# A change to a kernel

A Trainium2 kernel in raw Bass. Each change is traced through the code before it is run; then its result is given, and at the end why.

## The inputs

From the reference program:

~~~python
kernel_name = 'mk_gnn_preln_d1_gnn_r8_da88e5'
~~~

The reference program's inputs, by name, type and shape:

~~~text
x: float32 [12500, 128]
src: int32 [412500]
dst: int32 [412500]
edge_attr_64: float32 [412500, 64]
L0_gnn_Wn: float32 [128, 128]
L0_gnn_bn: float32 [128]
L0_gnn_Wq: float32 [128, 128]
L0_gnn_bq: float32 [128]
L0_gnn_Wk: float32 [128, 128]
L0_gnn_bk: float32 [128]
L0_gnn_Wv: float32 [128, 128]
L0_gnn_bv: float32 [128]
L0_gnn_We: float32 [64, 128]
L0_gnn_be: float32 [128]
L0_gnn_A1: float32 [384, 128]
L0_gnn_b1: float32 [128]
L0_gnn_A2: float32 [128, 8]
L0_gnn_b2: float32 [8]
L0_gnn_gamma: float32 [128]
L0_gnn_beta: float32 [128]
~~~

## The kernel

This version passes the check below. Parts that the changes do not touch are left out, as marked.

~~~python
from collections import namedtuple
from contextlib import ExitStack
import concourse.bass as bass
from concourse import mybir
P = 128
PER = 8
GE = P * PER
UNROLL = 4
COPIES = 4
HALF = PER // 2
WIN = 64
EPS = 1e-5
# ... lines 13 to 23 left out
START = 76
# ... lines 25 to 59 left out
Scores = namedtuple("Scores", "inside units first u_total u_rows q_bits lo_b onehot low mid raised kept ps_lo ps_z ps_s ps_sum u_in "
# ... lines 61 to 70 left out
def known(s):
    return isinstance(s, int)
def at_least(s, n):
    return (not known(s)) or s >= n
# ... lines 75 to 79 left out
def gnn_layer(nc, x, src, dst, edge, Wn, bn, Wq, bq, Wk, bk, Wv, bv, We, be, A1, b1, A2, b2,
# ... lines 81 to 118 left out
    with ExitStack() as ctx:
# ... lines 120 to 125 left out
        ident = sb("ident", [P, P])
# ... lines 127 to 139 left out
        win = sb("win", [P, UNROLL, 2 * D])
# ... lines 141 to 157 left out
        with ExitStack() as st:
# ... lines 159 to 235 left out
            with nc.Block() as block:
                @block.gpsimd
                def _(pool):
                    nc.gpsimd.memset(dgroup[:, CH - 1, :], 0).then_inc(made, 1)
                    nc.gpsimd.memset(eps[:], EPS).then_inc(made, 1)
                    nc.gpsimd.memset(ident[:], 0.0).then_inc(made, 1)
# ... lines 242 to 246 left out
                    nc.gpsimd.memset(win[:], 0.0).then_inc(made, 1)
# ... lines 248 to 253 left out
                    nc.gpsimd.affine_select(out=ident[:], in_=ident[:], compare_op=ALU.not_equal, fill=1.0,
# ... lines 255 to 278 left out
                    def add_bias(s, u):
# ... lines 280 to 282 left out
                        if at_least(s, 2):
# ... lines 284 to 350 left out
                def _(pe):
                    pe.wait_ge(made, N_MADE)
                    pe.wait_ge(w_in, 16 * FIRST_LOADS)
                    pe.transpose(ps_w[:, 0, 0:P], wq[:], ident[:])
                    pe.transpose(ps_w[:, 0, P:2 * P], wk[:], ident[:])
                    pe.transpose(ps_w[:, 0, 2 * P:2 * P + DE], we[:], ident[0:DE, 0:DE]).then_inc(w_turned, 1)
# ... lines 357 to 365 left out
                    def turn(s, u):
                        pe.wait_ge(xn_ready, s + 1)
                        if at_least(s, 2):
                            pe.wait_ge(hT_ready, s - 1)
                        for k in range(tiles(s)):
                            last = pe.transpose(ps_t[:, u % 2, k * P:(k + 1) * P], xn[:, u % 2, k, :], ident[:])
                        last.then_inc(turned, 1)
                    def project(s, u):
# ... lines 374 to 376 left out
                        for k in range(tiles(s)):
                            if at_least(s, 1) and k < ON_DVE:
                                pe.wait_ge(tab_ready, s * (2 * ON_DVE) - 2 * (ON_DVE - 1 - k))
                            elif at_least(s, 1):
# ... lines 381 to 390 left out
                    for c in range(CH):
                        pe.matmul(ps_w[:, 0, c * P:(c + 1) * P], dmin[:, c:c + 1].to_broadcast([P, P]), ident[:],
                                  start=True, stop=True)
                        last = pe.matmul(ps_w[:, 1, c * P:(c + 1) * P], dspan[:, c:c + 1].to_broadcast([P, P]), ident[:],
# ... lines 395 to 397 left out
                def _(act):
# ... lines 399 to 404 left out
                    def normal(s, u):
                        act.wait_ge(scale_chain, s * 2 + 2)
                        if at_least(s, 2):
# ... lines 408 to 413 left out
                    def relu(s, u):
                        act.wait_ge(turned, s + 1)
                        if at_least(s, 2):
# ... lines 417 to 419 left out
                    def copy_last(s, u):
                        act.wait_ge(m_ready, (s + 1) * NB)
                        if at_least(s, 2):
                            act.wait_ge(pool_tab_ready, (s - 1) * 2)
                        nc.scalar.activation(raw[:, u % 2, :], ps_m[:, NB - 1, :], ACT.Copy).then_inc(raw_ready, 1)
# ... lines 425 to 435 left out
                def _(dve):
# ... lines 437 to 455 left out
                    def add_bias(s, u):
                        if at_least(s, 2):
# ... lines 458 to 470 left out
                    def constants():
# ... lines 472 to 478 left out
                        nc.vector.tensor_copy(ident_b[:], ident[:]).then_inc(ready, 1)
                        nc.vector.tensor_copy(before_b[:], tri_f[:]).then_inc(ready, 1)
                    def weights_of():
# ... lines 482 to 486 left out
                        for u in range(UNROLL):
                            op = nc.vector.tensor_copy(win[0:DE, u, D:2 * D], ps_w[0:DE, 1, 2 * D:3 * D])
# ... lines 489 to 532 left out
        def one_by_one(lo, hi, step):
            for s in range(lo, hi):
                step(s, s % UNROLL)
        def looped(eng, lo, hi, step):
            assert lo % UNROLL == 0 and (hi - lo) % UNROLL == 0
            with eng.Fori(0, (hi - lo) // UNROLL) as i:
                for k in range(UNROLL):
                    step(i * UNROLL + (lo + k), k)
        LOOPS_END = UNROLL * (LAST // UNROLL)
        def group_steps(eng, step):
            one_by_one(0, UNROLL, step)
            looped(eng, UNROLL, LOOPS_END, step)
            one_by_one(LOOPS_END, NG, step)
# ... lines 546 to 604 left out
        def make_z(pe, o, i, k):
            g, n = i * o.units + k, o.ps_z.shape[1]
# ... lines 607 to 610 left out
            for c in range(UNIT):
                pe.matmul(o.ps_z[:, k % n, c, :], o.u_rows[:, k % r, c, 1:U0], ident[:], is_transpose=True,
                          start=(c == 0), stop=False, skip_group_check=True)
            pe.wait_ge(o.one_ready, g + 1)
            for m in range(BITS):
                last = pe.matmul(o.ps_z[:, k % n, :, :].rearrange("p c e -> p (c e)"), o.q_bits[:, k % r, m * D:(m + 1) * D],
# ... lines 617 to 664 left out
        def scale_z(act, o, i, k):
# ... lines 666 to 669 left out
            nc.scalar.activation(o.low[:, k % n, :, :], o.ps_z[:, k % o.ps_z.shape[1], :, :], ACT.Copy, scale=SLOPE
# ... lines 671 to 686 left out
        def leaky_z(dve, o, i, k):
# ... lines 688 to 691 left out
            nc.vector.tensor_tensor(o.mid[:, k % n, :, :], o.low[:, k % o.low.shape[1], :, :], o.ps_z[:, k % o.ps_z.shape[1], :, :], ALU.max
                                    ).then_inc(o.mid_ready, 1)
        with ExitStack() as st:
# ... lines 695 to 710 left out
            edges = tmp("edges", [P, UNROLL, PER, P])
            mixed = tmp("mixed", [P, 2, PER, P])
            hot = tmp("hot", [P, 2, PER, NBK], BF16)
            twos = tmp("twos", [P, HALF, NBK], BF16)
# ... lines 715 to 723 left out
            ps_e = psum("ps_e", [P, HALF, P])
            ps_early = psum("ps_early", [P, 512])
            ps_row = psum("ps_row", [P, 2, 2, 2 * D])
            ps_rank = psum("ps_rank", [P, 512])
            ps_dve = psum("ps_dve", [P, 512])
            ps_ls = psum("ps_ls", [P, 512])
            ps_s0 = ps_ls[:, 2 * P:]
            unit_made = sem("unit_made")
            o = Scores(inside=True, units=BODY, first=0, u_total=INSIDE,
# ... lines 733 to 736 left out
                       ps_lo=ps_ls[:, 0:2 * P].bitcast(BF16).rearrange("p (a c e) -> p a c e", a=1, c=UNIT),
                       ps_z=psum("ps_z0", [P, 1, UNIT, P]), ps_s=ps_s0, ps_sum=ps_s0,
                       u_in=[sem(f"u_in0_{r}") for r in range(RING)],
                       lo_ready=sem("lo_ready0"), lo_spread=unit_made, one_ready=sem("one_ready0"), z_ready=unit_made,
# ... lines 741 to 753 left out
            feats_ready = sem("feats_ready")
            onehot_ready = sem("onehot_ready")
            hot_ready = sem("hot_ready")
            twos_ready = sem("twos_ready")
            fours_ready = sem("fours_ready")
            full_ready = sem("full_ready")
            based = sem("based")
            held_ready = sem("held_ready")
            alike_ready = sem("alike_ready")
            slot_chain = sem("slot_chain")
            slot_ready = sem("slot_ready")
            limit_ready = sem("limit_ready")
            rows_made = sem("rows_made")
            row_done = sem("row_done")
            lo_done = sem("lo_done")
            base_set = sem("base_set")
            pass_seen = sem("pass_seen")
            ok_chain = sem("ok_chain")
            scattered = [sem(f"scattered{u}") for u in range(UNROLL)]
            q_in = [sem(f"q_in{u}") for u in range(UNROLL)]
            q_out = [sem(f"q_out{u}") for u in range(UNROLL)]
            q_top = sem("q_top")
            q_rest = sem("q_rest")
            q_mid = sem("q_mid")
            q_low = sem("q_low")
            early_in = [sem("early_in0"), sem("early_in1")]
            early_ready = sem("early_ready")
            early_spotted = sem("early_spotted")
            early_weighed = sem("early_weighed")
            early_summed = sem("early_summed")
            early_copied = sem("early_copied")
            early_out = sem("early_out")
            bounds = [0, FIRST] + list(range(SEG, NG, SEG)) + [NG]
            NSEG = len(bounds) - 1
            NQ = NT // 2
            STEADY = (QUICK - START) // UNROLL
            LAST_BODY = bodies(o) - 1
            END = units_left(o, LAST_BODY) - 1
            HELD_UP = [START + UNROLL * ((NT // 2 * p - AHEAD) // UNROLL) for p in range(DONE - 1)] + [QUICK + 4 * UNROLL]
            CHECKED = [p for p in range(DONE) if p != MASKED]
            AT_CUT = (CUT - 1 - START) // UNROLL
            LONG = 4 * UNROLL
            LONG_UNITS = LONG * 5 // 2
            FAST = (LOOPS_END - QUICK) // LONG
            FIRST_UNIT = [j * 5 // 2 for j in range(LONG + 1)]
            assert NT * (DONE - 1) - (STEADY * BODY + LONG_UNITS) > 2 * AHEAD
            assert START % UNROLL == 0 and (LOOPS_END - QUICK) % LONG == 0 and NG - LOOPS_END == 3
            assert STEADY * BODY + LONG_UNITS * FAST + 6 == INSIDE and LONG_UNITS % BODY == 0 and QUICK >= START + NT // 2 * (DONE - 2)
# ... lines 802 to 807 stand in the diff
            def early_row(b, q):
                return place_of(q % 2, b)[1]
            def wait_turned(eng, s, b):
                if known(s) and s == 0:
                    eng.wait_ge(begun, b + 1)
                else:
                    eng.wait_ge(rows_made, s * HALF - (HALF - 1 - 2 * b))
            def wait_ranked(eng, s):
                if known(s) and s == 0:
                    eng.wait_ge(begun, 2)
                else:
                    eng.wait_ge(rows_made, s * HALF - 1)
            def staged(u):
                return o.u_rows[:, u, :, :].rearrange("p c f -> p (c f)")[:, 0:2 * D].rearrange("p (t f) -> p t f", t=2)
            def bits_of(u, m):
                return o.q_bits[:, 2 * u:2 * u + 2, m * D:(m + 1) * D]
            def split_here(s, late):
                return (not known(s)) or 0 <= s - PREP - late < NQ
            def steady(eng, first, end, step):
                with eng.Fori(first, end) as i:
                    for j in range(UNROLL):
                        early = (i * UNROLL + (j - FIRST_BODY * UNROLL), i * 2 + (j // 2 - FIRST_BODY * 2), j) if first > FIRST_BODY else None
                        step(i * UNROLL + (START + j), j, [(i, 2 * j), (i, 2 * j + 1)], early)
            def quick(eng, first, end, step):
                with eng.Fori(first, end) as i:
                    for j in range(LONG):
                        units = [unit_of(o, i * (LONG_UNITS // BODY) + STEADY, n) for n in range(FIRST_UNIT[j], FIRST_UNIT[j + 1])]
                        n = QUICK - SUMS + j
                        step(i * LONG + (QUICK + j), j % UNROLL, units, (i * LONG + n, i * (LONG // 2) + n // 2, j % UNROLL))
            def one_body(i, step):
                for j in range(UNROLL):
                    s = i * UNROLL + START + j
                    step(s, j, [(i, 2 * j), (i, 2 * j + 1)], early_at(s))
            def last_body(step):
# ... lines 842 to 847 stand in the diff
                else:
                    steady(eng, 1, FIRST_BODY - 1, step)
                    raise_first()
                    one_body(FIRST_BODY - 1, step)
                one_body(FIRST_BODY, step)
                steady(eng, FIRST_BODY + 1, STEADY, step)
                quick(eng, 0, FAST, step)
                last_body(step)
            with nc.Block() as block:
                @block.sync
                def _(sp):
                    def load_indices(c):
                        g0, g1 = bounds[c], min(bounds[c + 1], FULL)
                        if c:
                            sp.wait_ge(index_in, 32 * c)
                        if c >= 2:
                            sp.wait_ge(index_chain, 4 * (c - 1))
                        for there, here in ((src, src_c), (dst, dst_c)):
                            sp.dma_start(here[:, c % 2, 0:g1 - g0, :], there[g0 * GE:g1 * GE].rearrange("(g p j) -> p g j", p=P, j=PER)
                                         ).then_inc(index_in, 16)
                            if c == NSEG - 1:
                                sp.dma_start(here[:, c % 2, g1 - g0:g1 - g0 + 1, :],
                                             there[TAIL0:E].rearrange("(g p j) -> p g j", p=P, j=PER)).then_inc(index_in, 16)
                    def empty(b, h):
                        sp.dma_start(slots_tab[h][bass.ds(b * CAPS[h] + FILLED[h] * P, TAILS[h] * P), :].rearrange("(p c) f -> p c f", p=P),
                                     no_row[:].to_broadcast([P, TAILS[h], RW])).then_inc(emptied[h], 16)
                    def load_edges(s, u):
                        e0 = group_edges(s)
                        if at_least(s, UNROLL):
                            wait_turned(sp, s - UNROLL, 1)
                            sp.sem_inc(passed, 1)
                        sp.dma_start(edges[:, u, :, 0:DE], edge[bass.ds(e0, GE), :].rearrange("(p j) f -> p j f", p=P)
                                     ).then_inc(edges_in[u], 16)
                    def load_window(s, u):
                        if at_least(s, UNROLL):
                            sp.wait_ge(rows_made, s * HALF - HALF * (UNROLL - 1))
                        sp.sem_inc(passed, 1)
                        row = sp.value_load(base_i[0:1, bass.ds(s, 1)], min_val=0, max_val=N - WIN)
                        sp.dma_start(win[DE:P, u, :], kv_tab[bass.ds(row, WIN), :]).then_inc(win_in[u], 16)
                    def load(s, u):
                        if in_group(s, 0):
                            load_edges(s, u)
                        load_window(s - 1, (u - 1) % UNROLL)
                    def load_q(n, u):
                        if at_least(n, UNROLL):
                            sp.wait_ge(q_low, n - (UNROLL - 1))
                            sp.sem_inc(passed, 1)
                        sp.dma_start(staged(u), nodes_of(q_tab, n * 2, 2)).then_inc(q_in[u], 16)
# ... lines 896 to 929 left out
                    def load_one(t, p):
                        b = 2 * (t - START) - NT * p
                        load_both(t, t % UNROLL, t - START if p < 2 else None, p, NT * p + b, NT * p + b, b, early_at(t))
                    def load_span(p, first, end):
                        b0 = 2 * (first - START) - NT * p
                        n0 = first - SUMS
                        with sp.Fori(0, (end - first) // UNROLL) as i:
                            for j in range(UNROLL):
                                b = i * 8 + (b0 + 2 * j)
                                n = n0 + j
                                load_both(i * UNROLL + (first + j), (first + j) % UNROLL, i * UNROLL + (first - START + j) if p < 2 else None,
# ... lines 941 to 944 left out
                    def load_pass(p):
                        first = START + NT // 2 * p
# ... lines 947 to 986 left out
                    with sp.If(flag):
# ... lines 988 to 993 left out
                        one_by_one(3, 8, load)
                        load_indices(2)
                        looped(sp, 8, PREP, load)
                        load_indices(3)
                        one_by_one(PREP, 20, load_prep)
                        load_indices(4)
                        looped(sp, 20, 32, load_prep)
                        load_indices(5)
                        looped(sp, 32, 44, load_prep)
                        load_indices(6)
                        looped(sp, 44, 56, load_prep)
                        load_indices(7)
                        looped(sp, 56, 60, load_prep)
                        one_by_one(60, 68, load_prep)
                        looped(sp, 68, START, load)
                        for u in range(UNROLL):
                            sp.wait_ge(q_out[u], 16 * ((NQ + UNROLL - 1 - u) // UNROLL))
                        for p in range(DONE - 1):
                            load_pass(p)
                        load_quick()
                        load(NG, NG % UNROLL)
                @block.gpsimd
                def _(pool):
                    def scatter(s, u, h):
                        pool.wait_ge(slot_ready, s + 1)
                        pool.wait_ge(lo_done, s + 1)
                        for k in range(0, HALF, 2):
                            pool.wait_ge(row_done, s * HALF + (k + 2))
                            pool.sem_inc(passed, 1)
                            for j in range(2 * k, 2 * k + 4):
                                pool.indirect_dma_start(slots_tab[h], bass.IndirectOffsetOnAxis(slot_i[:, u, j:j + 1], 0),
                                                        rows[:, u, j, :], None).then_inc(scattered[u], 16)
                    flag = pool.value_load(local_i[0:1, 0:1], min_val=0, max_val=1)
                    with pool.If(flag):
                        nc.gpsimd.memset(rows[:, :, :, 2 * D + 1:RW], 0.0).then_inc(padded, 1)
                        one_by_one(0, UNROLL, lambda s, u: scatter(s, u, 0))
                        looped(pool, UNROLL, EARLY, lambda s, u: scatter(s, u, 0))
                        pool.wait_ge(emptied[0], 16 * NT)
                        looped(pool, EARLY, CUT - 2, lambda s, u: scatter(s, u, 0))
                        pool.wait_ge(emptied[1], 16 * NT)
                        one_by_one(CUT - 2, CUT + 2, lambda s, u: scatter(s, u, 0 if s < CUT else 1))
                        looped(pool, CUT + 2, SPREAD, lambda s, u: scatter(s, u, 1))
                        pool.wait_ge(early_ready, 1)
                        nc.gpsimd.partition_all_reduce(first_top[:, 1:2], first_top[:, 0:1], P, RMAX).then_inc(early_ready, 1)
                        looped(pool, SPREAD, LOOPS_END, lambda s, u: scatter(s, u, 1))
                        one_by_one(LOOPS_END, NG, lambda s, u: scatter(s, u, 1))
                        for u in range(UNROLL):
                            pool.wait_ge(scattered[u], 16 * PER * ((NG + UNROLL - 1 - u) // UNROLL))
                @block.tensor
                def _(pe):
                    def turn_half(s, u, b):
# ... lines 1045 to 1054 stand in the diff
                        if at_least(s, 1):
                            pe.wait_ge(based, s)
                        for j in range(2):
                            pe.matmul(ps_rank[:, 0:NBK], before_b[:], fours[:, u % 2, j, :], start=(j == 0), stop=False,
                                      skip_group_check=True)
                        for j in range(2):
# ... lines 1061 to 1075 stand in the diff
                        make_rows(s, u, 0)
                        make_rows(s, u, 1)
                        turn_half(s + 1, (u + 1) % UNROLL, 1)
# ... lines 1079 to 1099 stand in the diff
                        if has_unit(o, i, k + 1):
                            spread_lo(pe, o, *unit_of(o, i, k + 1))
                        if ended(o, i, k - 2):
                            sum_heads(pe, o, *ended(o, i, k - 2))
                        make_z(pe, o, i, k).then_inc(unit_made, 1)
                    def sum_early(n, b, q):
                        pe.wait_ge(early_spotted, n + 1)
                        pe.wait_ge(early_weighed, n + 1)
                        if q % 2 == 0 and not (known(b) and b == 0):
                            pe.wait_ge(early_copied, b)
                        for c in range(UNIT):
                            last = pe.matmul(ps_early[:, 0:D], early_spot[:, q % 2, c, :], early_v[:, q, c, 0:D],
                                             start=(q % 2 == 0 and c == 0), stop=(q % 2 == 1 and c == UNIT - 1), skip_group_check=True)
                        if q % 2 == 1:
                            last.then_inc(early_summed, 1)
                    def both(s, u, units, early):
                        v, more, late = (u + 1) % UNROLL, in_group(s, 1), len(units) // 2
                        if more:
                            turn_half(s + 1, v, 0)
                        make_rows(s, u, 0)
                        make_rows(s, u, 1)
                        for n in units[:late]:
                            unit(*n)
                        if more:
                            turn_half(s + 1, v, 1)
                            rank(s + 1, v)
                        make_rows(s, u, 2)
                        make_rows(s, u, 3)
                        for n in units[late:]:
                            unit(*n)
                        if early is not None:
                            sum_early(*early)
                    flag = pe.value_load(local_i[0:1, 0:1], min_val=0, max_val=1)
                    with pe.If(flag):
# ... lines 1134 to 1139 stand in the diff
                        spread_lo(pe, o, 0, 0).then_inc(unit_made, 1)
                        both_steps(pe, both)
                        batch_heads(pe, o, LAST_BODY, END).then_inc(unit_made, 1)
                        sum_heads(pe, o, LAST_BODY, END).then_inc(unit_made, 1)
                @block.scalar
# ... lines 1145 to 1151 stand in the diff
                                act.wait_ge(scattered[u], count(s, u, 16 * PER, -UNROLL))
                            act.wait_ge(hot_ready, s + 1)
                            nc.scalar.activation(rows[:, u, :, D], lo_all[:, bass.ds(s, 1), :].rearrange("p a j -> p (a j)"),
                                                 ACT.Copy).then_inc(lo_done, 1)
# ... lines 1156 to 1162 stand in the diff
                    def top_bits(n, u):
                        act.wait_ge(q_in[u], count(n, u, 16))
                        if at_least(n, UNROLL):
                            act.wait_ge(q_out[u], count(n, u, 16, -UNROLL))
                        nc.scalar.activation(bits_of(u, 0), staged(u), ACT.Copy).then_inc(q_top, 1)
                    def step(s, u):
                        copy_rows(s, u, 0)
                        copy_feats(s + 1, (u + 1) % UNROLL, 0)
                        copy_rows(s, u, 1)
                        copy_rows(s, u, 2)
                        copy_feats(s + 1, (u + 1) % UNROLL, 1)
                        copy_rows(s, u, 3)
                    def prep_step(s, u):
                        if split_here(s, 1):
                            middle_bits(s - (PREP + 1), (u - 1) % UNROLL)
                        if split_here(s, 0):
                            top_bits(s - PREP, u)
                        step(s, u)
                    def unit(i, k):
                        scale_z(act, o, i, k)
                        if ended(o, i, k - 1):
                            raise_heads(act, o, *ended(o, i, k - 1))
                    def raise_first():
                        act.wait_ge(early_ready, 2)
                        nc.scalar.mul(first_top[:, 2:3], first_top[:, 1:2], -1.0 / H).then_inc(early_ready, 1)
                        act.wait_ge(early_ready, 3)
                        nc.scalar.activation(early_weight[:], score[:, 0:SOONER * NT * UNIT], ACT.Exp, bias=first_top[:, 2:3], scale=1.0 / H
                                             ).then_inc(early_ready, 1)
                    def weigh_early(n, b, q):
                        if known(n) and n == 0:
                            act.wait_ge(early_ready, 4)
                        act.wait_ge(early_in[q // 2], b // 2 * 32 + 32 if known(b) else (b - q // 2) * 16 + 32)
                        for c in range(UNIT):
                            at = b * UNIT + (q % 2 * (NT * UNIT) + c)
                            op = nc.scalar.activation(early_v[:, q, c, 0:D], early_v[:, q, c, 0:D], ACT.Copy, scale=early_weight[:, bass.ds(at, 1)])
                        op.then_inc(early_weighed, 1)
                    def copy_part(b):
                        act.wait_ge(early_summed, b + 1)
                        if not (known(b) and b == 0):
                            act.wait_ge(early_out, b * 16)
                        nc.scalar.activation(early_part[:], ps_early[:, 0:D], ACT.Copy).then_inc(early_copied, 1)
                    def store_part(b):
                        act.wait_ge(early_copied, b + 1)
                        act.dma_start(part_tab[:, bass.ds(b * D, D)], early_part[:]).then_inc(early_out, 16)
                    def both(s, u, units, early):
                        late = len(units) // 2
                        copy_rows(s, u, 0)
                        if in_group(s, 1):
                            copy_feats(s + 1, (u + 1) % UNROLL, 0)
                        copy_rows(s, u, 1)
                        if early is not None and early[2] % 2 == 0 and not (known(early[1]) and early[1] == 0):
                            copy_part(early[1] - 1)
                        for n in units[:late]:
                            unit(*n)
                        if early is not None:
                            weigh_early(*early)
                        copy_rows(s, u, 2)
                        if in_group(s, 1):
                            copy_feats(s + 1, (u + 1) % UNROLL, 1)
                        copy_rows(s, u, 3)
                        for n in units[late:]:
                            unit(*n)
                        if early is not None and early[2] % 2 == 0 and not (known(early[1]) and early[1] == 0):
                            store_part(early[1] - 1)
                    flag = act.value_load(local_i[0:1, 0:1], min_val=0, max_val=1)
                    with act.If(flag):
# ... lines 1229 to 1240 stand in the diff
                        store_part(NT - 1)
                        act.wait_ge(early_out, 16 * NT)
                @block.vector
                def _(dve):
                    def indices(c):
                        g0, g1 = bounds[c], bounds[c + 1]
                        n = g1 - g0
                        dve.wait_ge(index_in, 32 * (c + 1) if c < NSEG - 1 else 32 * c + 64)
                        first = base_neg[:, g0:g1].rearrange("p (g k) -> p g k", k=1).to_broadcast([P, n, PER])
                        nc.vector.tensor_tensor(rel_all[:, g0:g1, :], dst_c[:, c % 2, 0:n, :], first, ALU.add)
                        nc.vector.tensor_scalar(share[:, 0:n, :], src_c[:, c % 2, 0:n, :], 0.5 - NT / 2, 1.0 / NT, ALU.add, ALU.mult
                                                ).then_inc(index_chain, 1)
                        dve.wait_ge(index_chain, 4 * c + 1)
                        nc.vector.tensor_scalar(share[:, 0:n, :], share[:, 0:n, :], WHOLE, None, ALU.add).then_inc(index_chain, 1)
                        dve.wait_ge(index_chain, 4 * c + 2)
                        nc.vector.tensor_scalar(lo_all[:, g0:g1, :], share[:, 0:n, :], -WHOLE, None, ALU.add).then_inc(index_chain, 1)
                        dve.wait_ge(index_chain, 4 * c + 3)
                        nc.vector.scalar_tensor_tensor(bkt_all[:, g0:g1, :], lo_all[:, g0:g1, :], -float(NT), src_c[:, c % 2, 0:n, :],
                                                       ALU.mult, ALU.add).then_inc(index_chain, 1)
                        dve.wait_ge(index_chain, 4 * c + 4)
                        if c == NSEG - 1:
                            nc.vector.tensor_tensor(bkt_all[:, LAST, :], bkt_all[:, LAST, :], dump[:], ALU.max
                                                    ).then_inc(index_chain, 1)
                            dve.wait_ge(index_chain, 4 * c + 5)
                    def one_hot(s, u):
                        if at_least(s, UNROLL):
                            wait_turned(dve, s - UNROLL, 1)
                        nc.vector.tensor_tensor(edges[:, u, :, DE:P],
                                                iota_p[:, 0:WIN].rearrange("p (a b) -> p a b", a=1).to_broadcast([P, PER, WIN]),
                                                rel_all[:, bass.ds(s, 1), :].rearrange("p a (j o) -> p (a j) o", o=1).to_broadcast([P, PER, WIN]),
                                                ALU.is_equal).then_inc(onehot_ready, 1)
                    def buckets(s):
                        return bkt_all[:, bass.ds(s, 1), :].rearrange("p a j -> p (a j)")
                    def bucket(s, u):
                        if at_least(s, 2):
                            wait_ranked(dve, s - 2)
                        nc.vector.tensor_tensor(hot[:, u % 2, :, :],
                                                iota_p[:, 0:NBK].rearrange("p (a b) -> p a b", a=1).to_broadcast([P, PER, NBK]),
                                                buckets(s).rearrange("p (j o) -> p j o", o=1).to_broadcast([P, PER, NBK]),
                                                ALU.is_equal).then_inc(hot_ready, 1)
                        dve.wait_ge(hot_ready, s + 1)
                        nc.vector.tensor_tensor(twos[:], hot[:, u % 2, 0:HALF, :], hot[:, u % 2, HALF:PER, :], ALU.add).then_inc(twos_ready, 1)
                        dve.wait_ge(twos_ready, s + 1)
                        nc.vector.tensor_tensor(fours[:, u % 2, :, :], twos[:, 0:2, :], twos[:, 2:HALF, :], ALU.add).then_inc(fours_ready, 1)
                    def compare(s):
                        nc.vector.tensor_tensor(alike[:], buckets(s).rearrange("p (j o) -> p j o", o=1).to_broadcast([P, PER, PER]),
                                                buckets(s).rearrange("p (o j) -> p o j", o=1).to_broadcast([P, PER, PER]),
                                                ALU.is_equal).then_inc(alike_ready, 1)
                    def last_free(s):
                        if at_least(s, 1):
# ... lines 1291 to 1293 left out
                    def pick(s, u):
                        wait_ranked(dve, s)
                        if at_least(s, 1):
# ... lines 1297 to 1306 left out
                    def slots(s, u, early, h):
                        if at_least(s, UNROLL):
# ... lines 1309 to 1381 left out
                    def find_first_top():
                        dve.wait_ge(o.scored, (FOUND - START) // UNROLL - 1)
# ... lines 1384 to 1411 left out
                    with dve.If(flag):
# ... lines 1413 to 1420 left out
                        one_by_one(0, UNROLL, early_step)
                        indices(1)
                        looped(dve, UNROLL, PREP, early_step)
                        indices(2)
                        one_by_one(PREP, PREP + UNROLL, prep_step)
                        looped(dve, PREP + UNROLL, 24, prep_step)
                        indices(3)
                        looped(dve, 24, 36, prep_step)
                        indices(4)
                        looped(dve, 36, 48, prep_step)
                        indices(5)
                        looped(dve, 48, 60, prep_step)
                        indices(6)
                        one_by_one(60, 64, prep_step)
                        looped(dve, 64, EARLY, early_step)
                        count_early()
                        check_pass(0)
                        looped(dve, EARLY, START - UNROLL, step)
                        indices(7)
                        one_by_one(START - UNROLL, START, step)
# ... lines 1441 to 1445 left out
                        for p in CHECKED[1:-1]:
                            stops[(HELD_UP[p] - START) // UNROLL] = lambda p=p: check_pass(p)
                        stops[(FOUND - START) // UNROLL] = find_first_top
# ... lines 1449 to 1534 left out
        with ExitStack() as st:
# ... lines 1536 to 1565 left out
            with ExitStack() as ps1:
# ... lines 1567 to 1569 left out
                o = Scores(inside=False, units=LEFT_BODY, first=INSIDE, u_total=NU - INSIDE,
# ... lines 1571 to 1574 left out
                           ps_lo=psum1("ps_lo", [P, 3, UNIT, P]), ps_z=psum1("ps_z", [P, 3, UNIT, P]), ps_s=psum1("ps_s", [P, 512]),
# ... lines 1576 to 1601 left out
        with ExitStack() as st:
# ... lines 1603 to 1616 left out
            with ExitStack() as s1:
# ... lines 1618 to 1621 left out
                edgeT = tmp1("edgeT", [P, 2, HALF, P])
# ... lines 1623 to 1651 left out
            with ExitStack() as ps2:
                sp_z = ps2.enter_context(nc.psum_tensor("sp_z", [P, 2, PER, P], F32))
                sp_e = ps2.enter_context(nc.psum_tensor("sp_e", [P, HALF, P], F32))
# ... lines 1655 to 1685 left out
        with nc.Block() as block:
            @block.sync
            def _(sp):
# ... lines 1689 to 1731 left out
                def load1(s, u):
                    e0 = group_edges(s)
                    if at_least(s, UNROLL):
# ... lines 1735 to 1740 left out
                def load2(s, u):
                    e0 = group_edges(s)
                    if at_least(s, UNROLL):
# ... lines 1744 to 1768 left out
            def _(pool):
# ... lines 1770 to 1784 left out
                def gather1(s, u):
                    pool.wait_ge(s_in[u], count(s, u, 48))
                    if at_least(s, UNROLL):
# ... lines 1788 to 1795 left out
                def gather2(s, u):
                    pool.wait_ge(i_in[u], count(s, u, 32))
                    if at_least(s, UNROLL):
# ... lines 1799 to 1803 left out
                def scatter2(s, u):
                    pool.wait_ge(row_chain, s * 3 + 3)
                    for j in range(PER):
                        if j % HALF == 0:
                            pool.wait_ge(x_copied, s * 2 + (j // HALF + 1))
                        if at_least(s, 1) or j:
# ... lines 1810 to 1841 left out
            def _(pe):
# ... lines 1843 to 1882 left out
                def turn1(s, u):
                    pe.wait_ge(s_in[u], count(s, u, 48))
                    if at_least(s, 1):
                        pe.wait_ge(sl_edgeT, s)
                    for k in range(HALF):
                        last = pe.transpose(sp_e[:, k, :], sl_edges[:, u, 2 * k:2 * k + 2, :].rearrange("p j f -> p (j f)"), ident[:])
                    last.then_inc(sl_turned, 1)
                def z1(s, u):
                    pe.wait_ge(sl_edgeT, s + 1)
                    pe.wait_ge(g_in[u], count(s, u, 32 * PER))
                    if at_least(s, 2):
                        pe.wait_ge(sl_mid_ready, s * 2 - 2)
                    for b in range(2):
                        lo = DE * b
                        pe.matmul(sp_z[:, u % 2, HALF * b:HALF * (b + 1), :].rearrange("p k e -> p (k e)"), w2[lo:lo + DE, :],
                                  edgeT[lo:lo + DE, u % 2, :, :].rearrange("p k e -> p (k e)"),
                                  start=True, stop=False, skip_group_check=True)
                        for k in range(HALF):
                            pe.matmul(sp_z[:, u % 2, HALF * b + k, :], kv_rows[:, u, 2 * k + b, D:2 * D], ident[:],
                                      start=False, stop=False, skip_group_check=True)
                            last = pe.matmul(sp_z[:, u % 2, HALF * b + k, :], sl_q[:, u, 2 * k + b, :], ident[:],
                                             start=False, stop=(k == HALF - 1), skip_group_check=True)
                        last.then_inc(sl_z, 1)
                def heads1(s, u):
                    pe.wait_ge(sl_mid_ready, s * 2 + 2)
                    if at_least(s, 1):
                        pe.wait_ge(sl_scored, s * 3 - 2)
                    for b in range(2):
                        for k in range(HALF):
                            j = 2 * k + b
                            last = pe.matmul(sp_s[:, j * H:(j + 1) * H], sl_mid[:, u % 2, HALF * b + k, :], a2[:], start=True, stop=True)
# ... lines 1914 to 1919 left out
                def spread_src(s, u):
                    pe.wait_ge(src_float, s + 1)
                    for b in range(2):
                        if at_least(s, 1):
                            pe.wait_ge(counted, s * 2 - (1 - b))
                        for j in range(HALF * b, HALF * (b + 1)):
                            last = pe.matmul(sp_src[:, j, :], src_f[:, u, j:j + 1].to_broadcast([P, P]), ident[:], start=True, stop=True)
                        last.then_inc(src_spread, 1)
                def combine(s, u):
                    for b in range(2):
                        pe.wait_ge(same_ready, s * 2 + (b + 1))
                        pe.wait_ge(weighed, s * 2 + (b + 1))
                        if at_least(s, 1):
                            pe.wait_ge(x_copied, s * 2 - (1 - b))
                        for j in range(HALF * b, HALF * (b + 1)):
# ... lines 1935 to 1947 left out
            def _(act):
# ... lines 1949 to 2016 left out
                def copy_edges(s, u):
                    act.wait_ge(sl_turned, s + 1)
                    if at_least(s, 2):
                        act.wait_ge(sl_z, s * 2 - 2)
                    nc.scalar.activation(edgeT[:, u % 2, :, :], sp_e[:], ACT.Copy).then_inc(sl_edgeT, 1)
                def scale1(s, u):
                    for b in range(2):
                        act.wait_ge(sl_z, s * 2 + (b + 1))
                        if at_least(s, 2):
                            act.wait_ge(sl_mid_ready, s * 2 - (3 - b))
                        h0, h1 = HALF * b, HALF * (b + 1)
                        nc.scalar.activation(sl_low[:, u % 2, h0:h1, :], sp_z[:, u % 2, h0:h1, :], ACT.Copy, scale=SLOPE
# ... lines 2029 to 2033 left out
                def prepare2(s, u):
                    act.wait_ge(i_in[u], count(s, u, 32))
                    if at_least(s, UNROLL):
# ... lines 2037 to 2039 left out
                    nc.scalar.activation(src_f[:, u, :], src_i[:, u, :], ACT.Copy).then_inc(src_float, 1)
                    nc.scalar.activation(w_now[:, u, :], sl_weight[:, bass.ds(s * PER, PER)], ACT.Copy).then_inc(w_ready, 1)
                def weigh2(s, u):
                    act.wait_ge(w_ready, s + 1)
                    act.wait_ge(kv_in[u], count(s, u, 16 * PER))
                    for b in range(2):
                        if at_least(s, 2):
                            act.wait_ge(x_made, s * 2 - (3 - b))
                        for j in range(HALF * b, HALF * (b + 1)):
                            op = nc.scalar.activation(w_rows[:, u % 2, j, :], kv_rows[:, u, j, 0:D], ACT.Copy, scale=w_now[:, u, j:j + 1])
                        op.then_inc(weighed, 1)
                def copy_sums(s, u):
                    for b in range(2):
                        act.wait_ge(x_made, s * 2 + (b + 1))
                        if b == 0 and at_least(s, UNROLL):
                            act.wait_ge(added, s * (16 * PER) - 16 * PER * (UNROLL - 1))
                        h0, h1 = HALF * b, HALF * (b + 1)
                        nc.scalar.activation(summed[:, u, h0:h1, :], sp_x[:, h0:h1, :], ACT.Copy).then_inc(x_copied, 1)
# ... lines 2058 to 2083 left out
            def _(dve):
# ... lines 2085 to 2205 left out
                def leaky1(s, u):
                    if at_least(s, 2):
                        dve.wait_ge(sl_s, s - 1)
                    for b in range(2):
                        dve.wait_ge(sl_low_ready, s * 2 + (b + 1))
                        h0, h1 = HALF * b, HALF * (b + 1)
# ... lines 2212 to 2224 left out
                def compare(s, u):
                    for b in range(2):
                        dve.wait_ge(src_spread, s * 2 + (b + 1))
                        if b == 0 and at_least(s, 2):
                            dve.wait_ge(x_made, s * 2 - 2)
                        h0, h1 = HALF * b, HALF * (b + 1)
                        nc.vector.tensor_tensor(same[:, u % 2, h0:h1, :], sp_src[:, h0:h1, :],
                                                src_f[:, u, h0:h1].rearrange("p (j a) -> p j a", a=1).to_broadcast([P, HALF, P]),
# ... lines 2233 to 2237 left out
                    if at_least(s, UNROLL):
# ... lines 2239 to 2308 left out
~~~

## The check

Each version is built for the chip and then run in the instruction-level simulator with its race detector on. The run must end, and the outputs must be finite and agree with the reference within bounds. A version can fail by a data race, a semaphore race, a deadlock, NaN or inf, wrong values, a read of memory that it has not written, or a refusal by the build. The simulator fills memory that was never written with NaN and refuses most reads of bytes that still belong to an earlier tile.

## Change 1, to the kernel above

~~~diff
--- before.py
+++ after.py
@@ -802,6 +802,15 @@
             FIRST_BODY = (SUMS - START) // UNROLL
             assert (SUMS - START) % UNROLL == 0 and SUMS + SOONER * NT == LOOPS_END and SOONER == 2
             assert START + NT // 2 * SOONER + 2 * UNROLL <= FOUND < SPREAD < RAISED < SUMS < QUICK and SPREAD > CUT + 2
+            lead_in = [True]
+            def before_scores(s):
+                return s < START if known(s) else lead_in[0]
+            def turned_bank(s, b):
+                return ps_ls[:].rearrange("p (k e) -> p k e", k=HALF) if b and before_scores(s) else ps_e
+            def row_bank(s, k):
+                if k < 2 or not before_scores(s):
+                    return ps_row[:, k % 2, :, :]
+                return (o.ps_z[:, 0, :, :].rearrange("p c e -> p (c e)") if k == 2 else ps_early[:]).rearrange("p (j f) -> p j f", j=2)
             def early_at(s):
                 n = s - SUMS
                 return (n, n // 2, n % UNROLL) if 0 <= n < SOONER * NT else None
@@ -842,6 +851,7 @@
                 for j in range(3):
                     step(LOOPS_END + j, j, [(LAST_BODY, 2 * j), (LAST_BODY, 2 * j + 1)], None)
             def both_steps(eng, step, raise_first=None):
+                lead_in[0] = False
                 one_body(0, step)
                 if raise_first is None:
                     steady(eng, 1, FIRST_BODY, step)
@@ -1045,10 +1055,13 @@
                         if b == 0:
                             pe.wait_ge(edges_in[u], count(s, u, 16))
                             pe.wait_ge(onehot_ready, s + 1)
-                        if b or at_least(s, 1):
+                        if before_scores(s):
+                            if at_least(s, 1):
+                                pe.wait_ge(feats_ready, s * 2 + (b - 1))
+                        else:
                             pe.wait_ge(feats_ready, s * 2 + b)
                         for k in range(HALF):
-                            last = pe.transpose(ps_e[:, k, :], edges[:, u, b * HALF + k, :], ident[:])
+                            last = pe.transpose(turned_bank(s, b)[:, k, :], edges[:, u, b * HALF + k, :], ident[:])
                         return last
                     def rank(s, u):
                         pe.wait_ge(fours_ready, s + 1)
@@ -1061,15 +1074,22 @@
                             last = pe.matmul(ps_rank[:, NBK:2 * NBK], ones_b[:].to_broadcast([P, P]), fours[:, u % 2, j, :], start=False,
                                              stop=(j == 1), skip_group_check=True)
                         return last
-                    def make_rows(s, u, k):
+                    def make_rows(s, u, k, warm=False):
                         if k == 0:
                             pe.wait_ge(win_in[u], count(s, u, 16))
                         if k % 2 == 0:
                             pe.wait_ge(feats_ready, s * 2 + (k // 2 + 1))
-                        if k >= 2 or at_least(s, 1):
+                        if before_scores(s):
+                            if at_least(s, 1):
+                                pe.wait_ge(row_done, s * HALF + (k - 3))
+                        else:
                             pe.wait_ge(row_done, s * HALF + (k - 1))
+                        bank = row_bank(s, k)
+                        if warm:
+                            for j in range(2 * HALF):
+                                pe.matmul(bank[:, j // 2 % 2, j % 2 * P:(j % 2 + 1) * P], ident[:], ident[:], start=True, stop=True)
                         for j in (2 * k, 2 * k + 1):
-                            last = pe.matmul(ps_row[:, k % 2, j % 2, :], mixed[:, u % 2, j, :], win[:, u, :], start=True, stop=True)
+                            last = pe.matmul(bank[:, j % 2, :], mixed[:, u % 2, j, :], win[:, u, :], start=True, stop=True)
                         last.then_inc(rows_made, 1)
                     def step(s, u):
                         turn_half(s + 1, (u + 1) % UNROLL, 0)
@@ -1079,21 +1099,14 @@
                         rank(s + 1, (u + 1) % UNROLL)
                         make_rows(s, u, 2)
                         make_rows(s, u, 3)
-                    def keep_warm():
-                        for k in range(HALF):
-                            pe.matmul(o.ps_z[:, 0, k, :], ident[:], ident[:], start=True, stop=True)
                     def warm_step(s, u):
                         turn_half(s + 1, (u + 1) % UNROLL, 0)
-                        make_rows(s, u, 0)
+                        make_rows(s, u, 0, True)
                         make_rows(s, u, 1)
-                        keep_warm()
-                        keep_warm()
                         turn_half(s + 1, (u + 1) % UNROLL, 1)
                         rank(s + 1, (u + 1) % UNROLL)
-                        make_rows(s, u, 2)
+                        make_rows(s, u, 2, True)
                         make_rows(s, u, 3)
-                        keep_warm()
-                        keep_warm()
                     def unit(i, k):
                         if ended(o, i, k - 1):
                             batch_heads(pe, o, *ended(o, i, k - 1))
@@ -1134,6 +1147,7 @@
                         turn_half(0, 0, 0).then_inc(begun, 1)
                         turn_half(0, 0, 1)
                         rank(0, 0).then_inc(begun, 1)
+                        lead_in[0] = True
                         one_by_one(0, UNROLL, step)
                         looped(pe, UNROLL, START - UNROLL, warm_step)
                         one_by_one(START - UNROLL, START, step)
@@ -1145,7 +1159,7 @@
                 def _(act):
                     def copy_feats(s, u, b):
                         wait_turned(act, s, b)
-                        nc.scalar.activation(mixed[:, u % 2, HALF * b:HALF * (b + 1), :], ps_e[:], ACT.Copy).then_inc(feats_ready, 1)
+                        nc.scalar.activation(mixed[:, u % 2, HALF * b:HALF * (b + 1), :], turned_bank(s, b)[:, :, :], ACT.Copy).then_inc(feats_ready, 1)
                     def copy_rows(s, u, k):
                         if k == 0:
                             if at_least(s, UNROLL):
@@ -1156,7 +1170,7 @@
                         act.wait_ge(rows_made, s * HALF + (k + 1))
                         nc.scalar.activation(
                             rows[:, u, 2 * k:2 * k + 2, 0:2 * U0].rearrange("p j (a c) -> p j a c", a=2)[:, :, :, 0:D],
-                            ps_row[:, k % 2, :, :].rearrange("p j (a c) -> p j a c", a=2), ACT.Copy).then_inc(row_done, 1)
+                            row_bank(s, k).rearrange("p j (a c) -> p j a c", a=2), ACT.Copy).then_inc(row_done, 1)
                     def middle_bits(n, u):
                         act.wait_ge(q_rest, n + 1)
                         nc.scalar.activation(bits_of(u, 1), staged(u), ACT.Copy).then_inc(q_mid, 1)
@@ -1229,12 +1243,14 @@
                         copy_feats(0, 0, 0)
                         copy_feats(0, 0, 1)
                         act.wait_ge(padded, 1)
+                        lead_in[0] = True
                         one_by_one(0, UNROLL, step)
                         looped(act, UNROLL, PREP, step)
                         one_by_one(PREP, PREP + UNROLL, prep_step)
                         looped(act, PREP + UNROLL, 60, prep_step)
                         one_by_one(60, 64, prep_step)
-                        looped(act, 64, START, step)
+                        looped(act, 64, START - UNROLL, step)
+                        one_by_one(START - UNROLL, START, step)
                         both_steps(act, both, raise_first)
                         raise_heads(act, o, LAST_BODY, END)
                         copy_part(NT - 1)
~~~

### Trace

1. Hunks in order.
   - `lead_in`, `before_scores`, `turned_bank` and `row_bank` are new. They name ps_e, ps_ls, ps_row, ps_z0 and ps_early.
   - `both_steps` sets `lead_in[0] = False`.
   - `turn_half` gets new waits on feats_ready and a bank choice.
   - `make_rows` gets new waits on row_done, a bank choice, and 8 optional identity matmuls.
   - `keep_warm` is removed, and `warm_step` passes `True` for k=0 and k=2.
   - PE and ScalarE set `lead_in[0] = True` before their loops.
   - `copy_feats` and `copy_rows` read through the helpers.
   - ScalarE unrolls steps 72..75 (START = 76).

2. Shapes. `make_z` transposes `u_rows[..., 1:U0]` and accumulates a `D`-column stationary operand into `ps_z`, so D = 128 fits the code. `ps_ls` is [128, 512] fp32, one 2 KiB bank, and splits into 4 x 128. `ps_z0` is [128,1,4,128] with UNIT 4, so `"p c e -> p (c e)"` gives 512, and j=2 gives f=256=2D. `ps_early` is also 512. The warm slices end at 2*128 = 256. Every matmul output stays within one bank. No PSUM tensor is added: e 1, early 1, row 2, rank 1, dve 1, ls 1, z 1 make 8 banks.

3. Do PE and ScalarE choose the same bank for every step?
   - Known s is decided by `s < START`. Symbolic s is decided by `lead_in[0]`.
   - PE: `looped(pe, UNROLL, START - UNROLL, warm_step)` has s up to 71, and its s+1 is up to 72. All are below 76 and the flag is True.
   - Steps 72..75 are known. At s=75, `turn_half(76, ...)` gives ps_e for both halves.
   - ScalarE: its symbolic loops also end at 71, and the split `one_by_one(START - UNROLL, START, step)` makes `copy_feats(76, ..., 1)` known, hence ps_e. Without that split the symbolic 76 would have picked ps_ls; with it the two sides agree.
   - `both_steps` then clears the flag before `steady` and `quick`. The tensor block leaves it False, and the scalar block sets it True again before its own loops. Its earlier `copy_feats(0,0,b)` calls use a known 0.
   - `o` is rebound to the outside Scores only after this Block, as `unit` already needs.

4. Does the PE overwrite a turned bank that ScalarE still reads? feats_ready counts 2s+b+1 after half b of s.
   - s=0: no wait. Half 0 goes to ps_e and half 1 to ps_ls, both fresh. ScalarE waits for `begun` 1, then 2, and 2 comes from `rank(0,0)` after half 1. The Trainium skill's tensor-engine page states that MATMULs start and complete in program order, so the later increment covers the transposes.
   - s=1: b=0 waits for 1, which is the copy of (0,0) from ps_e. b=1 waits for 2, the copy of (0,1) from ps_ls.
   - s=40: the waits are 79 and 80, the copies (39,0) and (39,1).
   - s=75: the waits are 149 and 150. Each is the last reader of the same bank.
   - s=76: b=0 waits for 152, both copies of 75. b=1 waits for 153, the copy (76,0) from ps_e.

5. The arrival side: `rows_made >= s*HALF - (HALF-1-2*b)`. For s=1 these are 1 and 3. `turn_half(1,0)` stands before `make_rows(0,0)` (count 1), and `turn_half(1,1)` before `make_rows(0,2)` (count 3). `warm_step` keeps that order after `keep_warm` goes.

6. Row banks. row_done is 4s+k+1 after copy k of s.
   - s=0: four different banks, no wait.
   - s=1: k=0..3 wait for 1, 2, 3, 4, which are copies (0,k) from the same bank.
   - s=40: the waits are 157..160, copies (39,k).
   - s=75: the waits are 297..300, copies (74,k).
   - s=76: k=0 waits for 303, past (75,0) at 301. k=1 waits for 304, past (75,1) at 302. k=2 waits for 305, the copy (76,0) in row bank 0. k=3 waits for 306.
   The new distance of four is exactly one round of four banks.

7. Warm matmuls. They stand after the row_done wait, so the bank has no reader, and the real matmuls follow with `start=True` over all 2x256 columns. Output order on PE is program order. Operands are `ident`, fp32 and filled in an earlier Block. For k=2 the target is ps_z, and `make_rows(..., 2)` has already waited on its last copy. This removes the separate matmuls on ps_z, which would have overwritten data there.

8. Hand-over of ps_ls. The first score write is `spread_lo(pe, o, 0, 0)` after step 75. The last lead-in reader is copy_feats(75,1), count 152. PE waited for 152 at `turn_half(76,0)`, so the read is finished. Could stale written-bits in this bank corrupt the first scores? The flags in `spread_lo` and `batch_heads` are left out. The same columns are reused by later units, and the printed lines show no first-use exception.

9. Hand-over of ps_z and ps_early. ScalarE's last lead-in read of ps_z is copy (75,2), count 303. In `both(76)`, `make_rows(76,0)` waits for 303 before `unit(0,0)` reaches `make_z`, whose first write has `start=(c == 0)`. ps_early's last reader is (75,3), count 304, waited by `make_rows(76,1)`; `sum_early` begins much later, with a start at c=0. VectorE's printed code names neither ps_early nor ps_z before START; its left-out lines are not shown.

10. What else leaned on the stricter waits?
    - `mixed`: copy_feats(s+1,0) waits for rows_made 4s+1, so all matmuls of s-1 that read that slot are done.
    - `win`: `load_window` waits for 4s-12, all rows of s-4.
    - `edges`: reuse waits on the turned half of s-4.
    - `fours`: `wait_ranked(s-2)`, unchanged.
    - `ps_rank`: `based >= s`, unchanged and fed by VectorE, not by row_done.
    - `rows`: guarded by `scattered` on ScalarE.
    None of them used row_done on PE for its safety.

11. Cycle check at the joint. PE's `turn_half(76,0)` needs feats 152. ScalarE gives it in step 74 after rows_made 4*75-1 = 299, which is `make_rows(74,2)`, already issued. `make_rows(76,0)` needs row_done 303, which needs rows_made 303, issued in step 75. `turn_half(76,1)` needs 153, which needs rows_made 301 from `make_rows(75,0)`, earlier on PE. No cycle appears. The weaker waits before START can only release sooner.

12. Weighing. The riskiest new access is the half-1 transpose into ps_ls next to the score phase, together with rows in ps_z. `pe.wait_ge(feats_ready, s * 2 + b)` at s=76 closes the first, and `pe.wait_ge(row_done, s * HALF + (k - 1))` at s=76 closes the second. The remaining doubt is the unseen start flags and unseen VectorE lines. The forecast is a pass.

Verdict before the run: it passes the check (chance of passing: 88 in 100).

### Result

The version passed the check. It also gave the right result on a Trainium2 chip.

## Why change 1 passed

A near version failed with a data race:

~~~text
PsumBankConflict: PSUM bank conflict (core 0): PE WRITE(ps_ls) and the earlier Activation READ(ps_ls) both use PSUM bank 6, partitions 0-31, and nothing orders them: the earlier instruction is Activation instruction #803 and engine PE is only synchronized with Activation instructions through #800.
Prior Instruction I-16264 : ACT Activation wait:S[rows_made]>=R[Activation_tmp_16261] out=[dt.float32@mixed_set+512:[[2048, 128], [1, 512]]] in=[dt.float32@ps_ls_set:[[512, 128], [1, 512]], 0, 1, 0] func=ActivationFunctionType.Copy  update:S[feats_ready]++1
[cut]
~~~

From that version to this one:

~~~diff
--- before.py
+++ after.py
@@ -1250,5 +1250,6 @@
                         looped(act, PREP + UNROLL, 60, prep_step)
                         one_by_one(60, 64, prep_step)
-                        looped(act, 64, START, step)
+                        looped(act, 64, START - UNROLL, step)
+                        one_by_one(START - UNROLL, START, step)
                         both_steps(act, both, raise_first)
                         raise_heads(act, o, LAST_BODY, END)
~~~

The weak point is the last lead-in step, where `copy_feats(s + 1, ...)` runs with s + 1 = 76. `before_scores(s)` compares a known s with START but gives a symbolic s the flag `lead_in[0]`, still True. PE issues steps 72..75 with known s, so `turn_half(76, ..., 1)` writes `ps_e`. ScalarE must read the same bank, and `one_by_one(START - UNROLL, START, step)` makes its 76 known.

The near version had `looped(act, 64, START, step)`, so its last trip read `ps_ls` for half 1 of 76. The message fits that copy: an Activation reading `ps_ls`, writing `mixed_set+512` (even slot, second half), with a register wait on `rows_made`. PE's highest feats wait there, in `turn_half(76, ..., 1)`, needs 153, the copy of (76, 0). In ScalarE's order that copy is followed by row copies 1 and 2 and then copy (76, 1): three later, as #803 is after #800. Nothing ordered it before PE's write, likely `spread_lo(pe, o, 0, 0)`. It also copied the wrong bank.

With the split, the last lead-in read of `ps_ls` is (75, 1), count 152, for which `turn_half(76, ..., 0)` waits. The rule that decides the near failure is in the message, and the Trainium skill's PSUM page also calls two engines in one bank and quadrant a collision.

The trace in hindsight. The forecast was right. Step 3 decided it: it compared the bank choice of the two engines and stated that without the split the symbolic 76 would pick `ps_ls`. Step 8 added the count, 152, that frees the bank. Steps 8 and 9 rested on left-out lines: the start flags in `spread_lo` and `batch_heads`, and VectorE code before START. The simulator pass and the right result on the chip settle both doubts for this version.

To carry over. When a buffer choice depends on a Python-time test that treats loop indices and known integers differently, compare the choice on producer and consumer for the last trip, s + 1 included, and check that the bank's next writer waits for that reader.
